# A change to a kernel

A Trainium2 kernel in raw Bass. Each change is traced through the code before it is run; then its result is given, and at the end why.

## The inputs

The reference program's inputs, by name, type and shape:

~~~text
x: float32 [2, 64, 1024]
ctx_4096: float32 [2, 1024, 1024]
L0_xattn_x1_scale: float32 [1]
L0_xattn_x1_zp: float32 [1]
L0_xattn_x2_scale: float32 [1]
L0_xattn_x2_zp: float32 [1]
L0_attn_Wq: float32 [1024, 1024]
L0_attn_Wk: float32 [256, 1024]
L0_attn_Wv: float32 [256, 1024]
L0_attn_Wo: float32 [1024, 1024]
L0_ffn_qweight: int8 [1024, 1024]
L0_ffn_scales: float32 [1024]
L0_ffn_bias: float32 [1024]
L0_ffn_lora_A: float32 [16, 1024]
L0_ffn_lora_B: float32 [1024, 16]
~~~

## The kernel

This version passes the check below.

~~~python
import struct
from contextlib import ExitStack
import concourse.bass as bass
from concourse import mybir
P = 128
B, T, E = 2, 64, 1024
KT = E // P
HALF = 512
HKV, DH = 8, 32
A, R = 2, 4
G = 4
LORA_R = 16
LORA_SCALE = 2.0
EPS = 1e-5
HIGH_BYTE = 0x64
HALF_BASE = 1024.0
HALF_FILL = struct.unpack("<f", bytes([0, HIGH_BYTE, 0, HIGH_BYTE]))[0]
WIDEN = [(0, slice(0, 4)), (0, slice(4, 8)), (1, slice(0, 4)), (1, slice(4, 8))]
FILLS = [(0, 4), (4, 4), (8, 4), (12, 4)]
UNITS = B * KT
WARM_A, WARM_B, WARM_0, WARM_1 = 9, 3, 2, 4
F32 = mybir.dt.float32
F32R = mybir.dt.float32r
BF16 = mybir.dt.bfloat16
F16 = mybir.dt.float16
U8 = mybir.dt.uint8
I8 = mybir.dt.int8
ALU = mybir.AluOpType
ACT = mybir.ActivationFunctionType
AX = mybir.AxisListType
PIECES = [(0, 2), (2, 2), (4, 4)]
OUT_PIECES = [(0, HALF // 2), (HALF // 2, HALF), (HALF + HALF // 2, HALF // 2)]
A_COLS = 2 * LORA_R
WO_PIECES = [(0, 2 * P), (2 * P, 4 * P), (6 * P, 2 * P)]
WO_PAD = 16
def unit(b, k):
    return k * B + b
C_ID, C_COS, C_SIN, C_MASK = 0, P, P + DH, P + 2 * DH
C_ALL = P + 2 * DH + T
S1, S2, Z1, Z2 = range(4)
def build(nc, x, ctx_in, params, consts, wk_in, wv_in, wq_in, wo_in, qwT, aT, bT, bias, scales, out):
    with ExitStack() as es:
        def sb(name, shape, dt):
            return es.enter_context(nc.sbuf_tensor(name, shape, dt))
        def sem(name):
            return es.enter_context(nc.semaphore(name))
        def at(name, address, shape, dt):
            return nc.alloc_sbuf_tensor_at(name, shape, dt, offset=address)
        banks = es.enter_context(nc.psum_tensor("bank", [P, 8 * HALF], F32))
        bank = [banks[:, i * HALF:(i + 1) * HALF] for i in range(8)]
        raw = sb("raw", [P, UNITS * E], F32)
        raw_at = nc.sbuf_base - 4 * UNITS * E
        turned = sb("turned", [P, 4 * E], F32)
        turned_at = nc.sbuf_base - 16 * E
        ctxq = sb("ctxq", [P, UNITS * E], F16)
        ctx_bytes = ctxq[:, :].bitcast(U8).rearrange("p (n two) -> p n two", two=2)
        wq = sb("wq", [P, 2, KT, HALF], F32)
        wq_at = nc.sbuf_base - 4 * KT * E
        wk = sb("wk", [P, KT, R * A * DH], F32)
        wv = sb("wv", [P, KT, R * A * DH], F32)
        cst = sb("cst", [P, C_ALL], F32)
        par = sb("par", [P, 4], F32)
        sc = sb("sc", [P, 9], F32)
        z_u8 = sb("z_u8", [P, 1], U8)
        xs = sb("xs", [P, E], F32)
        x0r = sb("x0r", [P, E], F32)
        x1 = sb("x1", [P, E], F32)
        x1c = sb("x1c", [P, E], F32)
        nrm = sb("nrm", [P, E], F32)
        nT = sb("nT", [P, KT, P], F32)
        y_u8 = sb("y_u8", [P, E], U8)
        warmb = sb("warmb", [P, HALF], BF16)
        q1 = sb("q1", [P, E], BF16)
        q1T = sb("q1T", [P, KT, P], BF16)
        shift_parts = sb("shift_parts", [P, 2, T], F16)
        identb = sb("identb", [P, P], BF16)
        maskb = sb("maskb", [P, G, T], BF16)
        stats = sb("stats", [P, 2, 6], F32)
        mv = sb("mv", [P, 2], F32)
        psum = sb("psum", [P, 3, 3], F32)
        mean = sb("mean", [P, 3], F32)
        sqsum = sb("sqsum", [P, 3], F32)
        rs = sb("rs", [P, 3, 5], F32)
        rot_tab = sb("rot_tab", [P, 2 * DH], F32)
        rowsum = sb("rowsum", [P, 2], F32)
        warm = sb("warm", [P, 1], F32)
        kr = sb("kr", [P, A * R * DH], F32)
        v2 = sb("v2", [P, B, A * R * DH], F32)
        kT = sb("kT", [P, A, P], F32)
        rmax = sb("rmax", [P, A, R, G], F32)
        rsum = sb("rsum", [P, A, R, G], F32)
        rinv = sb("rinv", [P, A, R, G], F32)
        ripS = x0r[:, :].rearrange("p (a i t) -> p a i t", a=A, i=G)
        rinvX = sb("rinvX", [P, A, HALF], F32)
        lora = sb("lora", [P, P], F32R)
        bTs = sb("bTs", [P, E], F32)
        aTs = sb("aTs", [P, KT, LORA_R], F32)
        wo_row = raw[:, 0:KT * (WO_PAD + E)].rearrange("p (k n) -> p k n", k=KT)
        wo, wo_sum = wo_row[:, :, WO_PAD:], wo_row[:, :, WO_PAD - 1]
        late_at = KT * (WO_PAD + E)
        late = raw[:, late_at:UNITS * E]
        qw_words = late[:, 0:2 * E].bitcast(mybir.dt.int32).rearrange("p (k n) -> p k n", k=KT)
        qw8 = late[:, 0:2 * E].bitcast(I8).rearrange("p (k n) -> p k n", k=KT)
        qwa = at("qwa", wq_at, [P, KT, A_COLS + E], F32R)
        aF, qwf = qwa[:, :, 0:A_COLS], qwa[:, :, A_COLS:A_COLS + E]
        n_hi, n_lo = (at(name, raw_at + 4 * (late_at + (2 + j) * E), [P, KT, P], F32R)
                      for j, name in enumerate(("n_hi", "n_lo")))
        dn4 = late[:, 4 * E:4 * E + P]
        bF = at("bF", turned_at + 12 * E, [P, E], F32R)
        scl = late[:, 5 * E:6 * E]
        bia = late[:, 6 * E:7 * E]
        unused = [q1[:, :], q1T[:, :, :].rearrange("p k t -> p (k t)")]
        att = ctxq[:, :].bitcast(F32)
        sS = att[:, 0:2048].rearrange("p (a r i t) -> p a r i t", a=A, r=R, i=G)
        eS = att[:, 2048:4096].rearrange("p (a r i t) -> p a r i t", a=A, r=R, i=G)
        pT = att[:, 4096:6144].rearrange("p (a r m t) -> p a r m t", a=A, r=R, m=2)
        qr = att[:, 6144:7168]
        rot = att[:, 7168:8192]
        qT = turned[:, 0:E].rearrange("p (k t) -> p k t", k=KT)
        cT = turned[:, E:2 * E].rearrange("p (k t) -> p k t", k=KT)
        base = turned[:, 2 * E:3 * E]
        outs = att[:, 0:E]
        sq_out = rot
        ident = cst[:, C_ID:C_ID + P]
        cos, sin = rot_tab[:, 0:DH], rot_tab[:, DH:2 * DH]
        XT = [None, [bank[0], bank[6], bank[1]], [bank[2], bank[3], bank[4]]]
        XP = [bank[2], bank[3]]
        QP, KP, VP = bank[7], bank[5], bank[6]
        KTP, QTP = bank[0], [bank[1], bank[7]]
        SCO = [bank[2], bank[3], bank[4], bank[5]]
        score_pairs = [banks[:, (2 + 2 * j) * HALF:(4 + 2 * j) * HALF].rearrange("p (r n) -> p r n", r=2)
                       for j in range(2)]
        PTP = [bank[2], bank[4]]
        CTP, RIP = [[bank[0], bank[1]], [bank[3], bank[5]]], [bank[6], bank[7]]
        WOP = [bank[0], bank[1], bank[6]]
        FFP = [bank[5], bank[7], bank[1]]
        LDP = bank[0]
        LUP = [bank[6], bank[2]]
        s_par, s_cst, s_x = sem("par_loaded"), sem("ident_loaded"), sem("x_loaded")
        s_tabs = sem("rotary_and_mask_loaded")
        s_ctx = [sem(f"ctx{c}_loaded") for c in range(KT + 1)]
        s_wq = [sem(f"wq{c}_loaded") for c in range(4)]
        s_wk, s_wv = sem("wk_loaded"), sem("wv_loaded")
        s_wo = [sem(f"wo{c}_loaded") for c in range(4)]
        s_qw, s_scl, s_bia = sem("qw_loaded"), sem("scales_loaded"), sem("bias_loaded")
        s_aT, s_bT = sem("aT_loaded"), sem("bT_loaded")
        s_out = sem("out_stored")
        s_warm = sem("warm_ready")
        s_wb = sem("keep_warm_operand_ready")
        s_sc = sem("scalars_step")
        s_cb = sem("bf16_ident_ready")
        s_mb = sem("bf16_mask_ready")
        s_parts = sem("zero_point_rest_split")
        s_bn = sem("bn_stats_done")
        s_mv = sem("mean_var_ready")
        s_var = sem("variance_ready")
        s_sd = sem("deviation_ready")
        s_nw = sem("newton_step")
        s_n0 = sem("x_normed")
        s_y = sem("q1_rounded")
        s_q1 = sem("q1_ready")
        s_row = sem("rowconst_ready")
        s_x0r = sem("x0r_ready")
        s_q1t = sem("q1_transposed")
        s_q1T = sem("q1T_ready")
        s_u8 = sem("ctx_rounded")
        s_u8a = sem("last_ctx_rounded_by_scalar")
        s_fill = [sem(f"high_bytes{c}_filled") for c in range(len(FILLS))]
        s_xp = sem("cross_product_done")
        s_x1 = sem("x1_ready")
        s_mean = sem("mean_ready")
        s_psum = sem("first_sums_added")
        s_cen = sem("centred")
        s_cena = sem("last_piece_centred")
        s_nt = sem("norm_transposed")
        s_nTa = sem("nT_first_half_ready")
        s_nTb = sem("nT_second_half_ready")
        s_sq = sem("squares_summed")
        s_tab = sem("rotation_tables_ready")
        s_q = sem("q_done")
        s_k = sem("k_done")
        s_v = sem("v_done")
        s_v2 = sem("v2_ready")
        s_rp = sem("rotation_products")
        s_rk = sem("rotated")
        s_qt = sem("q_transposed")
        s_qT = sem("qT_ready")
        s_kt = sem("k_transposed")
        s_kT = sem("kT_ready")
        s_s = sem("scores_done")
        s_max = sem("rowmax_ready")
        s_sub = sem("scores_shifted")
        s_exp = sem("exp_ready")
        s_pt = sem("exp_transposed")
        s_pT = sem("pT_ready")
        s_c = sem("attention_done")
        s_sum = sem("rowsum_ready")
        s_inv = sem("rinv_ready")
        s_rX = sem("rinvX_ready")
        s_rt = sem("rinv_transposed")
        s_rip = sem("rinv_transposed_copied")
        s_cT = sem("cT_ready")
        s_o = sem("wo_done")
        s_ws, s_wsv = sem("wo_rows_summed"), sem("first_wo_rows_summed")
        s_x1c = sem("x1_less_mean_ready")
        s_x2 = sem("x2_centred")
        s_x2b = sem("x2_plus_bias")
        s_qwf = sem("qwf_ready")
        s_aF, s_bh, s_bF = sem("aF_parts_ready"), sem("lora_B_high_ready"), sem("bF_parts_ready")
        s_hi, s_lo = sem("n_hi_ready"), sem("n_lo_ready")
        s_dn, s_ldT = sem("lora_down_spread"), sem("lora_down_transposed")
        s_lh, s_lora, s_lu = sem("lora_high_ready"), sem("lora_ready"), sem("lora_up_done")
        s_xl, s_ff, s_t, s_fin = sem("x2_plus_lora"), sem("ffn_done"), sem("scaled_ready"), sem("final_ready")
        block = es.enter_context(nc.Block())
        def halves():
            return [(h, slice(h * HALF, (h + 1) * HALF)) for h in range(2)]
        def ffn_out(j):
            at0 = A_COLS if j == 0 else 0
            return FFP[j][:, at0:at0 + OUT_PIECES[j][1]]
        def wide(piece):
            h, ks = piece
            cols = slice(h * HALF, (h + 1) * HALF)
            return qwf[:, ks, cols], qw8[:, ks, cols]
        def fill(engine, c):
            u0, n = FILLS[c]
            words = ctxq[:, u0 * E:(u0 + n) * E].bitcast(F32)
            engine.memset(words, HALF_FILL).then_inc(s_fill[c], 1)
        @block.sync
        def _(sp):
            sp.dma_start(xs[:, :], x).then_inc(s_x, 16)
            raw_v = raw[:, :].rearrange("p (k b n) -> p k b n", k=KT, b=B)
            for k in range(KT - 1):
                sp.dma_start(raw_v[:, k], ctx_in[k]).then_inc(s_ctx[k], 16)
            for h, cols in halves():
                sp.dma_start(raw_v[:, KT - 1, :, cols], ctx_in[KT - 1][:, :, cols]).then_inc(s_ctx[KT - 1 + h], 16)
            sp.dma_start(cst[:, P:C_ALL], consts[:, P:C_ALL]).then_inc(s_tabs, 16)
            sp.dma_start(wk[:, :, :], wk_in).then_inc(s_wk, 16)
            for c in range(4):
                h, kk = divmod(c, 2)
                ks = slice(4 * kk, 4 * kk + 4)
                sp.dma_start(wq[:, h, ks, :], wq_in[c]).then_inc(s_wq[c], 16)
                if c == 1:
                    sp.dma_start(wv[:, :, :], wv_in).then_inc(s_wv, 16)
            sp.wait_ge(s_u8, UNITS)
            sp.wait_ge(s_u8a, 2)
            for c in range(4):
                sp.dma_start(wo[:, 2 * c:2 * c + 2, :], wo_in[c]).then_inc(s_wo[c], 16)
                if c == 1:
                    sp.dma_start(aTs[:, :, :], aT.rearrange("p (k n) -> p k n", k=KT)).then_inc(s_aT, 16)
                    for j in range(P // LORA_R):
                        sp.dma_start(bTs[j * LORA_R:(j + 1) * LORA_R, :], bT).then_inc(s_bT, 16)
            sp.dma_start(qw_words, qwT.rearrange("(k p) n -> p k n", p=P)).then_inc(s_qw, 16)
            sp.dma_start(bia, bias.partition_broadcast(P)).then_inc(s_bia, 16)
            sp.dma_start(scl, scales.partition_broadcast(P)).then_inc(s_scl, 16)
            for j, (at0, n) in enumerate(OUT_PIECES):
                sp.wait_ge(s_fin, j + 1)
                sp.dma_start(out[:, at0:at0 + n], outs[:, at0:at0 + n]).then_inc(s_out, 16)
            sp.wait_ge(s_out, 16 * len(OUT_PIECES))
        @block.scalar
        def _(act):
            act.dma_start(par[:, :], params).then_inc(s_par, 16)
            act.dma_start(ident, consts[:, C_ID:C_ID + P]).then_inc(s_cst, 16)
            def deviation(i):
                act.wait_ge(s_var, i + 1)
                nc.scalar.activation(rs[:, i, 1:2], rs[:, i, 0:1], ACT.Sqrt).then_inc(s_sd, 1)
            def squares(i):
                if i == 1:
                    act.wait_ge(s_cen, 2)
                    act.wait_ge(s_cena, 1)
                else:
                    act.wait_ge(s_x2, len(WO_PIECES))
                nc.scalar.activation(sq_out, nrm[:, :], ACT.Square, accum_out=sqsum[:, i:i + 1]).then_inc(s_sq, 1)
            def centre_last(i, src):
                act.wait_ge(s_mean, i)
                nc.scalar.activation(nrm[:, HALF:E], src[:, HALF:E], ACT.Identity,
                                     bias=mean[:, i:i + 1]).then_inc(s_cena, 1)
            act.wait_ge(s_warm, 1)
            nc.scalar.activation(warm[:, :], warm[:, :], ACT.Sqrt).then_inc(s_warm, 1)
            deviation(0)
            act.wait_ge(s_y, 1)
            nc.scalar.activation(q1[:, :], y_u8[:, :], ACT.Identity, bias=sc[:, 3:4],
                                 accum_out=rowsum[:, 0:1]).then_inc(s_q1, 1)
            act.wait_ge(s_q1t, 1)
            nc.scalar.activation(q1T[:, :, :], XT[1][0][:, :].bitcast(BF16), ACT.Copy).then_inc(s_q1T, 1)
            act.wait_ge(s_fill[3], 1)
            u = unit(1, KT - 1)
            for h, cols in halves():
                act.wait_ge(s_ctx[KT - 1 + h], 16)
                nc.scalar.activation(ctx_bytes[:, u * E:(u + 1) * E, 0][:, cols], raw[:, u * E:(u + 1) * E][:, cols],
                                     ACT.Identity, scale=sc[:, 1:2], bias=par[:, Z2:Z2 + 1]).then_inc(s_u8a, 1)
            act.wait_ge(s_tabs, 16)
            nc.scalar.activation(maskb[:, :, :], cst[:, C_MASK:C_MASK + T].unsqueeze(1).to_broadcast([P, G, T]),
                                 ACT.Copy).then_inc(s_mb, 1)
            centre_last(1, x1)
            for j, (k, n) in enumerate(PIECES[0:2]):
                act.wait_ge(s_nt, j + 1)
                nc.scalar.activation(nT[:, k:k + n, :], XT[1][j][:, 0:n * P], ACT.Copy).then_inc(s_nTa, 1)
            squares(1)
            deviation(1)
            nc.scalar.activation(warm[:, :], warm[:, :], ACT.Exp).then_inc(s_warm, 1)
            act.wait_ge(s_kt, 1)
            nc.scalar.activation(kT[:, :, :], KTP[:, 0:2 * P], ACT.Copy).then_inc(s_kT, 1)
            def take_queries(a):
                act.wait_ge(s_qt, a + 1)
                nc.scalar.activation(qT[:, 4 * a:4 * a + 4, :], QTP[a][:, :], ACT.Copy).then_inc(s_qT, 1)
            def exponent(a, j):
                act.wait_ge(s_sub, 2 * a + j + 1)
                nc.scalar.activation(eS[:, a, 2 * j:2 * j + 2], sS[:, a, 2 * j:2 * j + 2], ACT.Exp,
                                     scale=float(DH) ** -0.5).then_inc(s_exp, 1)
            def take_pT(a, j):
                act.wait_ge(s_pt, 2 * a + j + 1)
                nc.scalar.activation(pT[:, a, 2 * j:2 * j + 2], PTP[j][:, :], ACT.Copy).then_inc(s_pT, 1)
            def take_inverse(a):
                act.wait_ge(s_rt, a + 1)
                nc.scalar.activation(ripS[:, a], RIP[a][:, :], ACT.Copy).then_inc(s_rip, 1)
            def sum_wo(k):
                act.wait_ge(s_wo[k // 2], 16)
                if k >= 4:
                    act.wait_ge(s_ws, k - 3)
                nc.scalar.activation(unused[k % 2], wo[:, k, :], ACT.Copy,
                                     accum_out=wo_sum[:, k:k + 1]).then_inc(s_ws, 1)
            take_queries(0)
            act.wait_ge(s_v, 1)
            act.wait_ge(s_nw, 8)
            for b in range(B):
                toks = slice(b * T, (b + 1) * T)
                for x in range(2):
                    nc.scalar.activation(v2[x * T:(x + 1) * T, b, :], VP[toks, 0:2 * P], ACT.Copy,
                                         scale=rs[toks, 1, 4:5]).then_inc(s_v2, 1)
            sum_wo(2)
            exponent(0, 0)
            exponent(0, 1)
            take_pT(0, 0)
            take_pT(0, 1)
            take_inverse(0)
            for k in (3, 4, 5):
                sum_wo(k)
            take_queries(1)
            for k in (6, 7):
                sum_wo(k)
            exponent(1, 0)
            exponent(1, 1)
            take_pT(1, 0)
            take_pT(1, 1)
            take_inverse(1)
            nc.scalar.activation(warm[:, :], warm[:, :], ACT.Sqrt).then_inc(s_warm, 1)
            act.wait_ge(s_qw, 16)
            nc.scalar.activation(*wide(WIDEN[3]), ACT.Copy).then_inc(s_qwf, 1)
            for j, (at0, n) in enumerate(WO_PIECES):
                act.wait_ge(s_nt, len(PIECES) + j + 1)
                nc.scalar.activation(n_hi[:, at0 // P:(at0 + n) // P, :], XT[2][j][:, 0:n], ACT.Copy).then_inc(s_hi, 1)
            squares(2)
            act.wait_ge(s_ff, 1)
            nc.scalar.activation(dn4.rearrange("p (c n) -> p c n", c=4),
                                 FFP[0][:, 0:A_COLS].unsqueeze(1).to_broadcast([P, 4, A_COLS]),
                                 ACT.Copy).then_inc(s_dn, 1)
            deviation(2)
            act.wait_ge(s_ldT, 1)
            nc.scalar.activation(lora[:, :], LDP[:, 0:P], ACT.Copy, scale=LORA_SCALE).then_inc(s_lh, 1)
        @block.gpsimd
        def _(pool):
            nc.gpsimd.memset(warmb[:, :], 1.0).then_inc(s_wb, 1)
            for c in (1, 2, 3):
                fill(nc.gpsimd, c)
            pool.wait_ge(s_row, 1)
            nc.gpsimd.tensor_scalar(x0r[:, :], xs[:, :], rowsum[:, 1:2], 0.0, ALU.add, ALU.add).then_inc(s_x0r, 1)
            pool.wait_ge(s_bT, 16 * (P // LORA_R))
            nc.gpsimd.tensor_copy(bF[:, :], bTs[:, :]).then_inc(s_bh, 1)
            pool.wait_ge(s_bh, 1)
            for q in (1, 3):
                rows = slice(q * P // 4, (q + 1) * P // 4)
                nc.gpsimd.tensor_tensor(bF[rows, :], bTs[rows, :], bF[rows, :], ALU.subtract).then_inc(s_bF, 1)
            pool.wait_ge(s_bF, 2)
            pool.wait_ge(s_rk, 3)
            pool.wait_ge(s_aT, 16)
            nc.gpsimd.tensor_copy(aF[:, :, 0:LORA_R], aTs[:, :, :]).then_inc(s_aF, 1)
            pool.wait_ge(s_aF, 1)
            nc.gpsimd.tensor_tensor(aF[:, :, LORA_R:A_COLS], aTs[:, :, :], aF[:, :, 0:LORA_R],
                                    ALU.subtract).then_inc(s_aF, 1)
            pool.wait_ge(s_qw, 16)
            for piece in WIDEN[:3]:
                nc.gpsimd.tensor_copy(*wide(piece)).then_inc(s_qwf, 1)
        @block.vector
        def _(dve):
            nc.vector.memset(warm[:, :], 1.0).then_inc(s_warm, 1)
            fill(nc.vector, 0)
            def newton(i):
                dve.wait_ge(s_sd, i + 1)
                nc.vector.reciprocal(rs[:, i, 2:3], rs[:, i, 1:2]).then_inc(s_nw, 1)
                dve.wait_ge(s_nw, 4 * i + 1)
                nc.vector.scalar_tensor_tensor(out=rs[:, i, 3:4], in0=rs[:, i, 2:3], scalar=rs[:, i, 0:1],
                                               in1=rs[:, i, 2:3], op0=ALU.mult, op1=ALU.mult).then_inc(s_nw, 1)
                dve.wait_ge(s_nw, 4 * i + 2)
                nc.vector.tensor_scalar(rs[:, i, 3:4], rs[:, i, 3:4], -0.5, 1.5, ALU.mult, ALU.add).then_inc(s_nw, 1)
                dve.wait_ge(s_nw, 4 * i + 3)
                nc.vector.tensor_tensor(rs[:, i, 4:5], rs[:, i, 3:4], rs[:, i, 2:3], ALU.mult).then_inc(s_nw, 1)
                dve.wait_ge(s_nw, 4 * i + 4)
            def centre(i, src, pieces):
                total = psum[:, i, 0:1]
                dve.wait_ge(s_x1, pieces)
                nc.vector.tensor_scalar(mean[:, i:i + 1], total, psum[:, i, pieces - 1:pieces], -1.0 / E,
                                        ALU.add, ALU.mult).then_inc(s_mean, 1)
                dve.wait_ge(s_mean, i)
                for k, n in PIECES[0:2]:
                    nc.vector.tensor_scalar(nrm[:, k * P:(k + n) * P], src[:, k * P:(k + n) * P], mean[:, i:i + 1],
                                            None, ALU.add).then_inc(s_cen, 1)
            def x2_centred(j):
                at0, n = WO_PIECES[j]
                cols = slice(at0, at0 + n)
                skip = 1 if j == 0 else 0
                dve.wait_ge(s_o, j + 1)
                nc.vector.tensor_tensor(nrm[:, cols], WOP[j][:, skip:skip + n], x1c[:, cols], ALU.add).then_inc(s_x2, 1)
            def split_low(j):
                k, n = WO_PIECES[j][0] // P, WO_PIECES[j][1] // P
                dve.wait_ge(s_hi, j + 1)
                nc.vector.tensor_tensor(n_lo[:, k:k + n, :], XT[2][j][:, 0:n * P].rearrange("p (k t) -> p k t", k=n),
                                        n_hi[:, k:k + n, :], ALU.subtract).then_inc(s_lo, 1)
            def variance(i):
                dve.wait_ge(s_sq, i)
                nc.vector.tensor_scalar(rs[:, i, 0:1], sqsum[:, i:i + 1], 1.0 / E, EPS,
                                        ALU.mult, ALU.add).then_inc(s_var, 1)
            dve.wait_ge(s_x, 16)
            for h, cols in halves():
                nc.vector.bn_stats(stats[:, h, :], xs[:, cols]).then_inc(s_bn, 1)
            dve.wait_ge(s_bn, 2)
            nc.vector.bn_aggr(mv[:, :], stats[:, :, :].rearrange("p a b -> p (a b)")).then_inc(s_mv, 1)
            dve.wait_ge(s_mv, 1)
            nc.vector.tensor_scalar(rs[:, 0, 0:1], mv[:, 1:2], EPS, None, ALU.add).then_inc(s_var, 1)
            dve.wait_ge(s_par, 16)
            nc.vector.reciprocal(sc[:, 0:2], par[:, S1:S2 + 1])
            nc.vector.tensor_copy(z_u8[:, :], par[:, Z1:Z1 + 1])
            nc.vector.tensor_tensor(sc[:, 2:3], par[:, S1:S1 + 1], par[:, S2:S2 + 1], ALU.mult)
            nc.vector.tensor_scalar(sc[:, 4:5], par[:, Z2:Z2 + 1], HALF_BASE, None, ALU.add).then_inc(s_sc, 1)
            dve.wait_ge(s_sc, 1)
            nc.vector.tensor_scalar(sc[:, 3:4], z_u8[:, :], -1.0, None, ALU.mult)
            nc.vector.tensor_scalar(sc[:, 6:7], sc[:, 4:5], sc[:, 2:3], -1.0, ALU.mult, ALU.mult).then_inc(s_sc, 1)
            dve.wait_ge(s_sc, 2)
            nc.vector.tensor_tensor(sc[:, 8:9], par[:, Z1:Z1 + 1], sc[:, 3:4], ALU.add).then_inc(s_sc, 1)
            dve.wait_ge(s_sc, 3)
            nc.vector.tensor_scalar(sc[:, 5:6], sc[:, 8:9], -1.0, None, ALU.mult)
            nc.vector.tensor_scalar(sc[:, 7:8], sc[:, 6:7], sc[:, 8:9], -float(E), ALU.mult, ALU.mult).then_inc(s_sc, 1)
            newton(0)
            nc.vector.tensor_scalar(nrm[:, :], xs[:, :], mv[:, 0:1], rs[:, 0, 4:5],
                                    ALU.subtract, ALU.mult).then_inc(s_n0, 1)
            dve.wait_ge(s_sc, 4)
            dve.wait_ge(s_n0, 1)
            nc.vector.tensor_scalar(y_u8[:, :], nrm[:, :], sc[:, 0:1], par[:, Z1:Z1 + 1],
                                    ALU.mult, ALU.add).then_inc(s_y, 1)
            dve.wait_ge(s_cst, 16)
            nc.vector.tensor_copy(identb[:, :], ident).then_inc(s_cb, 1)
            def quantise(u, cols):
                src = raw[:, u * E:(u + 1) * E]
                to = ctx_bytes[:, u * E:(u + 1) * E, 0]
                nc.vector.tensor_scalar(to[:, cols], src[:, cols], sc[:, 1:2], par[:, Z2:Z2 + 1],
                                        ALU.mult, ALU.add).then_inc(s_u8, 1)
            rest = sc[:, 5:6].to_broadcast([P, T])
            nc.vector.tensor_copy(shift_parts[:, 0, :], rest).then_inc(s_parts, 1)
            dve.wait_ge(s_parts, 1)
            nc.vector.tensor_tensor(shift_parts[:, 1, :], rest, shift_parts[:, 0, :], ALU.subtract).then_inc(s_parts, 1)
            for k in range(KT - 1):
                dve.wait_ge(s_ctx[k], 16)
                if k == 1:
                    dve.wait_ge(s_q1, 1)
                    nc.vector.tensor_scalar(rowsum[:, 1:2], rowsum[:, 0:1], sc[:, 6:7], sc[:, 7:8],
                                            ALU.mult, ALU.add).then_inc(s_row, 1)
                if k % 2 == 0:
                    dve.wait_ge(s_fill[k // 2], 1)
                for b in range(B):
                    quantise(unit(b, k), slice(0, E))
            for h, cols in halves():
                dve.wait_ge(s_ctx[KT - 1 + h], 16)
                quantise(unit(0, KT - 1), cols)
            dve.wait_ge(s_x0r, 1)
            for h, cols in halves():
                dve.wait_ge(s_xp, h + 1)
                nc.vector.scalar_tensor_tensor(out=x1[:, cols], in0=XP[h][:, :], scalar=sc[:, 2:3],
                                               in1=x0r[:, cols], op0=ALU.mult, op1=ALU.add,
                                               accum_out=psum[:, 1, h:h + 1]).then_inc(s_x1, 1)
            centre(1, x1, 2)
            dve.wait_ge(s_nt, 3)
            nc.vector.tensor_copy(nT[:, 4:8, :], XT[1][2][:, :].rearrange("p (k t) -> p k t", k=4)).then_inc(s_nTb, 1)
            variance(1)
            newton(1)
            dve.wait_ge(s_tabs, 16)
            nc.vector.tensor_scalar(rot_tab[:, :], cst[:, C_COS:C_COS + 2 * DH], rs[:, 1, 4:5], None,
                                    ALU.mult).then_inc(s_tab, 1)
            def rotate(n, src, dst, tmp, heads):
                s4 = src.rearrange("p (h d) -> p h d", d=DH)
                d3 = dst.rearrange("p (h d) -> p h d", d=DH)
                t3 = tmp.rearrange("p (h d) -> p h d", d=DH)
                hd = DH // 2
                nc.vector.tensor_tensor(d3, s4, cos.unsqueeze(1).to_broadcast([P, heads, DH]), ALU.mult)
                nc.vector.tensor_tensor(t3[:, :, 0:hd], s4[:, :, hd:DH],
                                        sin[:, 0:hd].unsqueeze(1).to_broadcast([P, heads, hd]), ALU.mult)
                nc.vector.tensor_tensor(t3[:, :, hd:DH], s4[:, :, 0:hd],
                                        sin[:, hd:DH].unsqueeze(1).to_broadcast([P, heads, hd]),
                                        ALU.mult).then_inc(s_rp, 1)
                dve.wait_ge(s_rp, n + 1)
                nc.vector.tensor_tensor(dst, dst, tmp, ALU.add).then_inc(s_rk, 1)
            dve.wait_ge(s_tab, 1)
            dve.wait_ge(s_k, 1)
            rotate(0, KP[:, 0:2 * P], kr[:, :], rot[:, HALF:HALF + 2 * P], 8)
            dve.wait_ge(s_q, 1)
            rotate(1, QP[:, :], qr[:, 0:HALF], rot[:, 0:HALF], 16)
            dve.wait_ge(s_wo[0], 16)
            for k in range(2):
                nc.vector.tensor_reduce(wo_sum[:, k:k + 1], wo[:, k, :], AX.X, ALU.add).then_inc(s_wsv, 1)
            def shift(a, j):
                n = 2 * a + j + 1
                dve.wait_ge(s_s, a + 1)
                s4 = score_pairs[j][:, :, 0:2 * P].rearrange("p r (i t) -> p r i t", i=G)
                top = rmax[:, a, 2 * j:2 * j + 2]
                nc.vector.tensor_reduce(top, s4, AX.X, ALU.max).then_inc(s_max, 1)
                dve.wait_ge(s_max, n)
                nc.vector.tensor_tensor(sS[:, a, 2 * j:2 * j + 2], s4, top.unsqueeze(3).to_broadcast([P, 2, G, T]),
                                        ALU.subtract).then_inc(s_sub, 1)
            def inverse_sums(a):
                for j in range(2):
                    dve.wait_ge(s_exp, 2 * a + j + 1)
                    nc.vector.tensor_reduce(rsum[:, a, 2 * j:2 * j + 2], eS[:, a, 2 * j:2 * j + 2], AX.X,
                                            ALU.add).then_inc(s_sum, 1)
                dve.wait_ge(s_sum, 2 * a + 2)
                nc.vector.reciprocal(rinv[:, a], rsum[:, a]).then_inc(s_inv, 1)
                dve.wait_ge(s_inv, a + 1)
                by_head = rinv[:, a].rearrange("p r i -> p i r").unsqueeze(3).to_broadcast([P, G, R, DH])
                nc.vector.tensor_copy(rinvX[:, a, :].rearrange("p (i r d) -> p i r d", i=G, d=DH),
                                      by_head).then_inc(s_rX, 1)
            def normalise(a):
                dve.wait_ge(s_c, a + 1)
                dve.wait_ge(s_rip, a + 1)
                for x in range(2):
                    nc.vector.tensor_tensor(cT[:, 4 * a + x:4 * a + 4:2, :],
                                            CTP[a][x][:, 0:2 * P].rearrange("p (m t) -> p m t", m=2),
                                            ripS[:, a, x:G:2, :], ALU.mult).then_inc(s_cT, 1)
            shift(0, 0)
            shift(0, 1)
            inverse_sums(0)
            normalise(0)
            dve.wait_ge(s_q, 2)
            rotate(2, QP[:, :], qr[:, HALF:E], rot[:, HALF:E], 16)
            shift(1, 0)
            shift(1, 1)
            inverse_sums(1)
            normalise(1)
            dve.wait_ge(s_o, 1)
            nc.vector.tensor_scalar(mean[:, 2:3], WOP[0][:, 0:1], -1.0 / E, mean[:, 1:2],
                                    ALU.mult, ALU.add).then_inc(s_mean, 1)
            dve.wait_ge(s_mean, 2)
            nc.vector.tensor_scalar(x1c[:, :], x1[:, :], mean[:, 2:3], None, ALU.add).then_inc(s_x1c, 1)
            dve.wait_ge(s_x1c, 1)
            x2_centred(0)
            x2_centred(1)
            def residual(x2_pieces, c0, c1):
                dve.wait_ge(s_x2, x2_pieces)
                nc.vector.scalar_tensor_tensor(out=base[:, c0:c1], in0=nrm[:, c0:c1], scalar=mean[:, 2:3],
                                               in1=bia[:, c0:c1], op0=ALU.subtract, op1=ALU.add).then_inc(s_x2b, 1)
            split_low(0)
            dve.wait_ge(s_bia, 16)
            residual(2, 0, 6 * P)
            x2_centred(2)
            split_low(1)
            split_low(2)
            residual(3, 6 * P, E)
            variance(2)
            newton(2)
            low = slice(P // 2, P)
            dve.wait_ge(s_lh, 1)
            nc.vector.scalar_tensor_tensor(out=lora[low, :], in0=LDP[low, 0:P], scalar=LORA_SCALE, in1=lora[low, :],
                                           op0=ALU.mult, op1=ALU.subtract).then_inc(s_lora, 1)
            def scaled(j):
                at0, n = OUT_PIECES[j]
                cols = slice(at0, at0 + n)
                dve.wait_ge(s_ff, j + 1)
                nc.vector.scalar_tensor_tensor(out=outs[:, cols], in0=ffn_out(j), scalar=rs[:, 2, 4:5],
                                               in1=scl[:, cols], op0=ALU.mult, op1=ALU.mult).then_inc(s_t, 1)
            def final(j):
                at0, n = OUT_PIECES[j]
                cols = slice(at0, at0 + n)
                dve.wait_ge(s_t, j + 1)
                dve.wait_ge(s_xl, 1 if at0 + n <= HALF else 2)
                nc.vector.tensor_tensor(outs[:, cols], outs[:, cols], base[:, cols], ALU.add).then_inc(s_fin, 1)
            def add_lora(h):
                cols = slice(h * HALF, (h + 1) * HALF)
                dve.wait_ge(s_x2b, h + 1)
                dve.wait_ge(s_lu, h + 1)
                nc.vector.scalar_tensor_tensor(out=base[:, cols], in0=LUP[h][:, :], scalar=rs[:, 2, 4:5],
                                               in1=base[:, cols], op0=ALU.mult, op1=ALU.add).then_inc(s_xl, 1)
            dve.wait_ge(s_scl, 16)
            scaled(0)
            add_lora(0)
            add_lora(1)
            final(0)
            for j in (1, 2):
                scaled(j)
                final(j)
        @block.tensor
        def _(pe):
            def keep_warm(n, spare):
                for _ in range(n):
                    nc.tensor.matmul(spare[:, 0:HALF], warmb[:, 0:P], warmb[:, :], start=True, stop=True)
            pe.wait_ge(s_wb, 1)
            pe.wait_ge(s_bn, 2)
            keep_warm(WARM_A, bank[7])
            pe.wait_ge(s_cb, 1)
            pe.wait_ge(s_q1, 1)
            q1p = XT[1][0][:, :].bitcast(BF16)
            for k in range(KT):
                last = nc.tensor.transpose(q1p[:, k * P:(k + 1) * P], q1[:, k * P:(k + 1) * P], identb[:, :])
            last.then_inc(s_q1t, 1)
            keep_warm(WARM_B, bank[7])
            pe.wait_ge(s_q1T, 1)
            pe.wait_ge(s_parts, 2)
            def cross(k, h):
                for n, lhsT in enumerate((lambda toks: shift_parts[:, 0, :], lambda toks: shift_parts[:, 1, :],
                                          lambda toks: q1T[:, k, toks])):
                    for b in range(B):
                        toks = slice(b * T, (b + 1) * T)
                        at0 = unit(b, k) * E + h * HALF
                        last = nc.tensor.matmul(XP[h][toks, :], lhsT(toks), ctxq[:, at0:at0 + HALF],
                                                start=(k == 0 and n == 0), stop=(k == KT - 1 and n == 2))
                if k == KT - 1:
                    last.then_inc(s_xp, 1)
            for k in range(KT - 2):
                pe.wait_ge(s_u8, B * (k + 1))
                for h in range(2):
                    cross(k, h)
            keep_warm(WARM_0, bank[6])
            pe.wait_ge(s_u8, B * (KT - 1))
            for h in range(2):
                cross(KT - 2, h)
                pe.wait_ge(s_u8, B * (KT - 1) + 1 + h)
                pe.wait_ge(s_u8a, 1 + h)
                cross(KT - 1, h)
            pe.wait_ge(s_cst, 16)
            keep_warm(WARM_1, bank[6])
            def transpose_centred():
                for j, (k, n) in enumerate(PIECES):
                    if j < 2:
                        pe.wait_ge(s_cen, j + 1)
                    else:
                        pe.wait_ge(s_cena, 1)
                    for m in range(n):
                        last = nc.tensor.transpose(XT[1][j][:, m * P:(m + 1) * P], nrm[:, (k + m) * P:(k + m + 1) * P],
                                                   ident)
                    last.then_inc(s_nt, 1)
            def project(dst, weight, k0, k1):
                for k in range(k0, k1):
                    last = nc.tensor.matmul(dst, nT[:, k, :], weight(k), start=(k == 0), stop=(k == KT - 1))
                return last
            def open_scores(r):
                nc.tensor.matmul(SCO[r][:, 0:2 * P], identb[:, :], maskb[:, :, :].rearrange("p i t -> p (i t)"),
                                 start=True, stop=False, skip_group_check=True)
            def queries(a, k0, k1):
                return project(QP[:, :], lambda k: wq[:, a, k, :], k0, k1)
            def transpose_queries(a):
                for i in range(G):
                    last = nc.tensor.transpose(QTP[a][:, i * P:(i + 1) * P],
                                               qr[:, (4 * a + i) * P:(4 * a + i + 1) * P], ident)
                last.then_inc(s_qt, 1)
            def scores(a):
                for pair in range(2):
                    for i in range(G):
                        for b in range(B):
                            for r in range(2 * pair, 2 * pair + 2):
                                rows, toks = slice(r * DH, (r + 1) * DH), slice(b * T, (b + 1) * T)
                                last = nc.tensor.matmul(SCO[r][toks, i * T:(i + 1) * T], qT[rows, 4 * a + i, toks],
                                                        kT[rows, a, toks], start=False, stop=True,
                                                        skip_group_check=True)
                last.then_inc(s_s, 1)
            def transpose_exp(a, j):
                pe.wait_ge(s_exp, 2 * a + j + 1)
                for r in range(2):
                    for m in range(2):
                        block = eS[:, a, 2 * j + r, 2 * m:2 * m + 2].rearrange("p x t -> p (x t)")
                        last = nc.tensor.transpose(PTP[j][:, (2 * r + m) * P:(2 * r + m + 1) * P], block, ident)
                last.then_inc(s_pt, 1)
            def attend(a):
                pe.wait_ge(s_pT, 2 * a + 2)
                for b in range(B):
                    toks = slice(b * T, (b + 1) * T)
                    for r in range(R):
                        heads = slice(a * P + r * DH, a * P + (r + 1) * DH)
                        for x in range(2):
                            rows = slice(x * T, (x + 1) * T)
                            dst = CTP[a][x][r * DH:(r + 1) * DH, 0:2 * P].rearrange("p (m t) -> p m t", m=2)
                            last = nc.tensor.matmul(dst[:, :, toks], v2[rows, b, heads], pT[rows, a, r, :, toks],
                                                    start=(b == 0), stop=True, skip_group_check=True)
                last.then_inc(s_c, 1)
            def transpose_inverse(a):
                pe.wait_ge(s_rX, a + 1)
                for i in range(G):
                    last = nc.tensor.transpose(RIP[a][:, i * P:(i + 1) * P], rinvX[:, a, i * P:(i + 1) * P], ident)
                last.then_inc(s_rt, 1)
            def output(a, j, k0, k1):
                at0, n = WO_PIECES[j]
                row0 = WO_PAD + at0
                if j == 0:
                    pe.wait_ge(s_wsv, 2)
                    pe.wait_ge(s_ws, 4 * a + 2)
                    row0, n = row0 - 1, n + 1
                for i in range(k0, k1):
                    k = 4 * a + (0, 2, 1, 3)[i]
                    if a == 1 and j == 0 and i in (0, 2):
                        pe.wait_ge(s_cT, 3 + i // 2)
                    last = nc.tensor.matmul(WOP[j][:, 0:n], cT[:, k, :], wo_row[:, k, row0:row0 + n],
                                            start=(k == 0), stop=(k == KT - 1))
                if 4 * a + k1 == KT:
                    last.then_inc(s_o, 1)
            def transpose_x2(j):
                k, n = WO_PIECES[j][0] // P, WO_PIECES[j][1] // P
                pe.wait_ge(s_x2, j + 1)
                for m in range(n):
                    last = nc.tensor.transpose(XT[2][j][:, m * P:(m + 1) * P], nrm[:, (k + m) * P:(k + m + 1) * P],
                                               ident)
                last.then_inc(s_nt, 1)
            pe.wait_ge(s_mb, 1)
            for h in range(2):
                pe.wait_ge(s_x1, h + 1)
                open_scores(h)
            transpose_centred()
            pe.wait_ge(s_wk, 16)
            for j, (k, n) in enumerate(PIECES[0:2]):
                pe.wait_ge(s_nTa, j + 1)
                project(KP[:, 0:2 * P], lambda k: wk[:, k, :], k, k + n)
            pe.wait_ge(s_nTb, 1)
            project(KP[:, 0:2 * P], lambda k: wk[:, k, :], 4, KT).then_inc(s_k, 1)
            pe.wait_ge(s_wq[0], 16)
            queries(0, 0, 4)
            pe.wait_ge(s_wq[1], 16)
            queries(0, 4, KT).then_inc(s_q, 1)
            pe.wait_ge(s_rk, 1)
            for a in range(A):
                last = nc.tensor.transpose(KTP[:, a * P:(a + 1) * P], kr[:, a * P:(a + 1) * P], ident)
            last.then_inc(s_kt, 1)
            pe.wait_ge(s_wv, 16)
            project(VP[:, 0:2 * P], lambda k: wv[:, k, :], 0, KT).then_inc(s_v, 1)
            pe.wait_ge(s_rk, 2)
            transpose_queries(0)
            pe.wait_ge(s_wq[2], 16)
            queries(1, 0, 1)
            for r in (2, 3):
                open_scores(r)
            pe.wait_ge(s_kT, 1)
            pe.wait_ge(s_qT, 1)
            scores(0)
            queries(1, 1, 4)
            transpose_exp(0, 0)
            pe.wait_ge(s_wq[3], 16)
            queries(1, 4, 5)
            transpose_exp(0, 1)
            queries(1, 5, 6)
            transpose_inverse(0)
            pe.wait_ge(s_v2, 2 * B)
            attend(0)
            queries(1, 6, KT).then_inc(s_q, 1)
            pe.wait_ge(s_cT, 2)
            for c in range(2):
                pe.wait_ge(s_wo[c], 16)
            output(0, 1, 0, 2)
            output(0, 2, 0, 1)
            pe.wait_ge(s_rk, 3)
            transpose_queries(1)
            for r in range(R):
                open_scores(r)
            output(0, 2, 1, 2)
            pe.wait_ge(s_qT, 2)
            scores(1)
            output(0, 1, 2, 4)
            output(0, 2, 2, 3)
            transpose_exp(1, 0)
            output(0, 2, 3, 4)
            transpose_exp(1, 1)
            output(0, 0, 0, 2)
            transpose_inverse(1)
            attend(1)
            output(0, 0, 2, 4)
            for c in (2, 3):
                pe.wait_ge(s_wo[c], 16)
            output(1, 0, 0, 4)
            output(1, 1, 0, 4)
            transpose_x2(0)
            output(1, 2, 0, 2)
            transpose_x2(1)
            output(1, 2, 2, 4)
            def product(n, src, j, k0, k1):
                at0, cols = OUT_PIECES[j]
                first = at0 if j == 0 else at0 + A_COLS
                width = cols + A_COLS if j == 0 else cols
                for k in range(k0, k1):
                    last = nc.tensor.matmul(FFP[j][:, 0:width], src[:, k, :], qwa[:, k, first:first + width],
                                            start=(n == 0 and k == 0), stop=(n == 1 and k == KT - 1))
                if n == 1 and k1 == KT:
                    last.then_inc(s_ff, 1)
            pe.wait_ge(s_qwf, 4)
            pe.wait_ge(s_aF, 2)
            pe.wait_ge(s_hi, 2)
            product(0, n_hi, 0, 0, 4)
            transpose_x2(2)
            product(0, n_hi, 0, 4, 6)
            pe.wait_ge(s_lo, 2)
            product(1, n_lo, 0, 0, 6)
            pe.wait_ge(s_hi, 3)
            product(0, n_hi, 0, 6, KT)
            pe.wait_ge(s_lo, 3)
            product(1, n_lo, 0, 6, KT)
            product(0, n_hi, 1, 0, 2)
            pe.wait_ge(s_dn, 1)
            nc.tensor.transpose(LDP[:, 0:P], dn4, ident).then_inc(s_ldT, 1)
            product(0, n_hi, 1, 2, 6)
            pe.wait_ge(s_bF, 2)
            pe.wait_ge(s_lora, 1)
            for h, cols in halves():
                nc.tensor.matmul(LUP[h][:, :], lora[:, :], bF[:, cols], start=True, stop=True).then_inc(s_lu, 1)
            product(0, n_hi, 1, 6, KT)
            product(1, n_lo, 1, 0, KT)
            product(0, n_hi, 2, 0, KT)
            product(1, n_lo, 2, 0, KT)
def _rope_tables(np):
    f = np.float32
    inv = (f(1.0) / f(500000.0) ** (np.arange(0, DH, 2, dtype=f) / f(DH))).astype(f)
    wavelen = f(2.0 * np.pi) / inv
    ctx_len, hi, lo, factor = 2048, 4.0, 1.0, 32.0
    cut_lo, cut_hi = ctx_len / hi, ctx_len / lo
    base = np.where(wavelen > cut_hi, inv / f(factor), inv).astype(f)
    smooth = (f(ctx_len) / wavelen - f(lo)) / f(hi - lo)
    smoothed = (f(1.0) - smooth) * base / f(factor) + smooth * base
    medium = ~(wavelen < cut_hi) & ~(wavelen > cut_lo)
    inv = np.where(medium, smoothed, base).astype(f)
    ang = np.arange(T, dtype=f)[:, None] * inv[None, :]
    c, s = np.cos(ang).astype(f), np.sin(ang).astype(f)
    return np.concatenate([c, c], 1), np.concatenate([-s, s], 1)
def kernel(**inputs):
    import numpy as _np
    import concourse.bacc as _bacc
    from concourse import mybir as _mybir
    from concourse.bass_utils import run_bass_kernel_spmd as _run
    f = _np.float32
    cos, sin = _rope_tables(_np)
    mask = _np.where(_np.tril(_np.ones((T, T), bool)), f(0), f(-1e30)).astype(f)
    consts = _np.concatenate([_np.eye(P, dtype=f)] + [_np.tile(t, (B, 1)) for t in (cos, sin, mask)], 1)
    def rows(n):
        return _np.asarray(inputs[n])
    params = _np.stack([_np.broadcast_to(rows("L0_xattn_" + n).reshape(1), (P,))
                        for n in ("x1_scale", "x2_scale", "x1_zp", "x2_zp")], 1)
    perm = _np.arange(E).reshape(A, R, G, DH).transpose(0, 2, 1, 3).reshape(-1)
    def by_tile(w):
        return w.reshape(KT, P, -1).transpose(1, 0, 2)
    arrays = {
        "x": rows("x").reshape(P, E),
        "ctx": rows("ctx_4096").reshape(B, KT, P, E).transpose(1, 2, 0, 3),
        "params": params,
        "consts": consts,
        "wk": by_tile(rows("L0_attn_Wk").T),
        "wv": by_tile(rows("L0_attn_Wv").T),
        "wq": rows("L0_attn_Wq")[perm].T.reshape(2, 4, P, 2, HALF).transpose(3, 0, 2, 1, 4).reshape(4, P, 4, HALF),
        "wo": rows("L0_attn_Wo").T[perm].reshape(4, 2, P, E).transpose(0, 2, 1, 3),
        "qwT": _np.ascontiguousarray(rows("L0_ffn_qweight").T).view(_np.int32),
        "aT": rows("L0_ffn_lora_A").T.reshape(KT, P, LORA_R).transpose(1, 0, 2).reshape(P, KT * LORA_R),
        "bT": rows("L0_ffn_lora_B").T,
        "bias": rows("L0_ffn_bias").reshape(E),
        "scales": rows("L0_ffn_scales").reshape(E),
    }
    arrays = {k + "_dram": _np.ascontiguousarray(v) for k, v in arrays.items()}
    nc = _bacc.Bacc("TRN2", target_bir_lowering=False, num_devices=1)
    args = [nc.dram_tensor(k, v.shape, _mybir.dt.from_np(v.dtype), kind="ExternalInput").ap()
            for k, v in arrays.items()]
    out = nc.dram_tensor("out_dram", (P, E), F32, kind="ExternalOutput").ap()
    build(nc, *args, out)
    r = _run(nc, [arrays], core_ids=[0])
    return r.results[0]["out_dram"].reshape(B, T, E)
~~~

## The check

Each version is built for the chip and then run in the instruction-level simulator with its race detector on. The run must end, and the outputs must be finite and agree with the reference within bounds. A version can fail by a data race, a semaphore race, a deadlock, NaN or inf, wrong values, a read of memory that it has not written, or a refusal by the build. The simulator fills memory that was never written with NaN and refuses most reads of bytes that still belong to an earlier tile.

## Change 1, to the kernel above

~~~diff
--- before.py
+++ after.py
@@ -29,6 +29,7 @@
 ACT = mybir.ActivationFunctionType
 AX = mybir.AxisListType
 PIECES = [(0, 2), (2, 2), (4, 4)]
+LAST_PIECES = [slice(0, HALF), slice(HALF, HALF + 2 * P), slice(HALF + 2 * P, E)]
 OUT_PIECES = [(0, HALF // 2), (HALF // 2, HALF), (HALF + HALF // 2, HALF // 2)]
 A_COLS = 2 * LORA_R
 WO_PIECES = [(0, 2 * P), (2 * P, 4 * P), (6 * P, 2 * P)]
@@ -138,7 +139,7 @@
         LUP = [bank[6], bank[2]]
         s_par, s_cst, s_x = sem("par_loaded"), sem("ident_loaded"), sem("x_loaded")
         s_tabs = sem("rotary_and_mask_loaded")
-        s_ctx = [sem(f"ctx{c}_loaded") for c in range(KT + 1)]
+        s_ctx = [sem(f"ctx{c}_loaded") for c in range(KT - 1 + len(LAST_PIECES))]
         s_wq = [sem(f"wq{c}_loaded") for c in range(4)]
         s_wk, s_wv = sem("wk_loaded"), sem("wv_loaded")
         s_wo = [sem(f"wo{c}_loaded") for c in range(4)]
@@ -214,6 +215,9 @@
         block = es.enter_context(nc.Block())
         def halves():
             return [(h, slice(h * HALF, (h + 1) * HALF)) for h in range(2)]
+        def xp_piece(j):
+            h, c0 = divmod(LAST_PIECES[j].start, HALF)
+            return XP[h][:, c0:c0 + LAST_PIECES[j].stop - LAST_PIECES[j].start]
         def ffn_out(j):
             at0 = A_COLS if j == 0 else 0
             return FFP[j][:, at0:at0 + OUT_PIECES[j][1]]
@@ -231,8 +235,8 @@
             raw_v = raw[:, :].rearrange("p (k b n) -> p k b n", k=KT, b=B)
             for k in range(KT - 1):
                 sp.dma_start(raw_v[:, k], ctx_in[k]).then_inc(s_ctx[k], 16)
-            for h, cols in halves():
-                sp.dma_start(raw_v[:, KT - 1, :, cols], ctx_in[KT - 1][:, :, cols]).then_inc(s_ctx[KT - 1 + h], 16)
+            for j, cols in enumerate(LAST_PIECES):
+                sp.dma_start(raw_v[:, KT - 1, :, cols], ctx_in[KT - 1][:, :, cols]).then_inc(s_ctx[KT - 1 + j], 16)
             sp.dma_start(cst[:, P:C_ALL], consts[:, P:C_ALL]).then_inc(s_tabs, 16)
             sp.dma_start(wk[:, :, :], wk_in).then_inc(s_wk, 16)
             for c in range(4):
@@ -241,8 +245,8 @@
                 sp.dma_start(wq[:, h, ks, :], wq_in[c]).then_inc(s_wq[c], 16)
                 if c == 1:
                     sp.dma_start(wv[:, :, :], wv_in).then_inc(s_wv, 16)
-            sp.wait_ge(s_u8, UNITS)
-            sp.wait_ge(s_u8a, 2)
+            sp.wait_ge(s_u8, B * (KT - 1) + len(LAST_PIECES))
+            sp.wait_ge(s_u8a, len(LAST_PIECES))
             for c in range(4):
                 sp.dma_start(wo[:, 2 * c:2 * c + 2, :], wo_in[c]).then_inc(s_wo[c], 16)
                 if c == 1:
@@ -284,8 +288,8 @@
             nc.scalar.activation(q1T[:, :, :], XT[1][0][:, :].bitcast(BF16), ACT.Copy).then_inc(s_q1T, 1)
             act.wait_ge(s_fill[3], 1)
             u = unit(1, KT - 1)
-            for h, cols in halves():
-                act.wait_ge(s_ctx[KT - 1 + h], 16)
+            for j, cols in enumerate(LAST_PIECES):
+                act.wait_ge(s_ctx[KT - 1 + j], 16)
                 nc.scalar.activation(ctx_bytes[:, u * E:(u + 1) * E, 0][:, cols], raw[:, u * E:(u + 1) * E][:, cols],
                                      ACT.Identity, scale=sc[:, 1:2], bias=par[:, Z2:Z2 + 1]).then_inc(s_u8a, 1)
             act.wait_ge(s_tabs, 16)
@@ -396,7 +400,8 @@
                 nc.vector.tensor_tensor(rs[:, i, 4:5], rs[:, i, 3:4], rs[:, i, 2:3], ALU.mult).then_inc(s_nw, 1)
                 dve.wait_ge(s_nw, 4 * i + 4)
             def centre(i, src, pieces):
-                total = psum[:, i, 0:1]
+                total = psum[:, 0, 0:1]
+                dve.wait_ge(s_psum, 1)
                 dve.wait_ge(s_x1, pieces)
                 nc.vector.tensor_scalar(mean[:, i:i + 1], total, psum[:, i, pieces - 1:pieces], -1.0 / E,
                                         ALU.add, ALU.mult).then_inc(s_mean, 1)
@@ -467,16 +472,19 @@
                     dve.wait_ge(s_fill[k // 2], 1)
                 for b in range(B):
                     quantise(unit(b, k), slice(0, E))
-            for h, cols in halves():
-                dve.wait_ge(s_ctx[KT - 1 + h], 16)
+            for j, cols in enumerate(LAST_PIECES):
+                dve.wait_ge(s_ctx[KT - 1 + j], 16)
                 quantise(unit(0, KT - 1), cols)
             dve.wait_ge(s_x0r, 1)
-            for h, cols in halves():
-                dve.wait_ge(s_xp, h + 1)
-                nc.vector.scalar_tensor_tensor(out=x1[:, cols], in0=XP[h][:, :], scalar=sc[:, 2:3],
+            for j, cols in enumerate(LAST_PIECES):
+                dve.wait_ge(s_xp, j + 1)
+                nc.vector.scalar_tensor_tensor(out=x1[:, cols], in0=xp_piece(j), scalar=sc[:, 2:3],
                                                in1=x0r[:, cols], op0=ALU.mult, op1=ALU.add,
-                                               accum_out=psum[:, 1, h:h + 1]).then_inc(s_x1, 1)
-            centre(1, x1, 2)
+                                               accum_out=psum[:, 1, j:j + 1]).then_inc(s_x1, 1)
+                if j == 1:
+                    dve.wait_ge(s_x1, 2)
+                    nc.vector.tensor_tensor(psum[:, 0, 0:1], psum[:, 1, 0:1], psum[:, 1, 1:2], ALU.add).then_inc(s_psum, 1)
+            centre(1, x1, 3)
             dve.wait_ge(s_nt, 3)
             nc.vector.tensor_copy(nT[:, 4:8, :], XT[1][2][:, :].rearrange("p (k t) -> p k t", k=4)).then_inc(s_nTb, 1)
             variance(1)
@@ -610,14 +618,15 @@
             keep_warm(WARM_B, bank[7])
             pe.wait_ge(s_q1T, 1)
             pe.wait_ge(s_parts, 2)
-            def cross(k, h):
+            def cross(k, h, c0=0, c1=HALF):
                 for n, lhsT in enumerate((lambda toks: shift_parts[:, 0, :], lambda toks: shift_parts[:, 1, :],
                                           lambda toks: q1T[:, k, toks])):
                     for b in range(B):
                         toks = slice(b * T, (b + 1) * T)
                         at0 = unit(b, k) * E + h * HALF
-                        last = nc.tensor.matmul(XP[h][toks, :], lhsT(toks), ctxq[:, at0:at0 + HALF],
-                                                start=(k == 0 and n == 0), stop=(k == KT - 1 and n == 2))
+                        last = nc.tensor.matmul(XP[h][toks, c0:c1], lhsT(toks), ctxq[:, at0 + c0:at0 + c1],
+                                                start=(k == 0 and n == 0),
+                                                stop=(k == KT - 1 and n == 2 and c1 == HALF))
                 if k == KT - 1:
                     last.then_inc(s_xp, 1)
             for k in range(KT - 2):
@@ -626,11 +635,13 @@
                     cross(k, h)
             keep_warm(WARM_0, bank[6])
             pe.wait_ge(s_u8, B * (KT - 1))
-            for h in range(2):
-                cross(KT - 2, h)
-                pe.wait_ge(s_u8, B * (KT - 1) + 1 + h)
-                pe.wait_ge(s_u8a, 1 + h)
-                cross(KT - 1, h)
+            for j, cols in enumerate(LAST_PIECES):
+                h, c0 = divmod(cols.start, HALF)
+                if c0 == 0:
+                    cross(KT - 2, h)
+                pe.wait_ge(s_u8, B * (KT - 1) + 1 + j)
+                pe.wait_ge(s_u8a, 1 + j)
+                cross(KT - 1, h, c0, c0 + cols.stop - cols.start)
             pe.wait_ge(s_cst, 16)
             keep_warm(WARM_1, bank[6])
             def transpose_centred():
@@ -715,7 +726,7 @@
                 last.then_inc(s_nt, 1)
             pe.wait_ge(s_mb, 1)
             for h in range(2):
-                pe.wait_ge(s_x1, h + 1)
+                pe.wait_ge(s_x1, 1 + 2 * h)
                 open_scores(h)
             transpose_centred()
             pe.wait_ge(s_wk, 16)
~~~

### Trace

1. The diff, hunk by hunk:
- `LAST_PIECES` = columns 0:512, 512:768, 768:1024.
- `s_ctx` grows to 7 + 3 = 10 semaphores.
- New `xp_piece(j)` gives slices of `XP` (banks 2 and 3).
- Sync: three loads for the last context tile; the waits on `s_u8` and `s_u8a` change before `wo` overwrites `raw`.
- Scalar: three roundings of unit (1, 7), counting `s_u8a`.
- `centre`: `total` becomes `psum[:, 0, 0:1]`, with a new wait on `s_psum`.
- Vector: three roundings of unit (0, 7), three `x1` pieces, one add into `psum[:, 0, 0:1]`, and `centre(1, x1, 3)`.
- Tensor: `cross` takes `c0, c1`; the last loop runs over three pieces; `stop` depends on `c1`.
- Tensor: the `open_scores` waits become `1 + 2 * h`.

2. Loads. For k = 0..6 the semaphores are `s_ctx[0..6]`; the pieces use `s_ctx[7]`, `[8]`, `[9]`. The list has exactly ten. Each gets a single 16, and the DMA page of the Trainium skill gives the full 16 as the sign that all the data has landed. Both consumers wait 16 on the same index before they read the same columns. Columns 0:512, 512:768 and 768:1024 cover 0:1024 with no gap.

3. Could `wo` overwrite `raw` before the last rounding has read it? DVE increments `s_u8` 7 × 2 = 14 times and then 3 times, making 17. Sync waits `B * (KT - 1) + len(LAST_PIECES)` = 14 + 3 = 17. ACT reaches 3 on `s_u8a`, and sync waits 3. The old `UNITS` = 16 would have been one short, but the line was changed. The overwrite is ordered.

4. PE waits. For j = 0, 1, 2 PE waits `s_u8` at 15, 16, 17 and `s_u8a` at 1, 2, 3. Each is incremented by one engine in order. `divmod(0, 512)` = (0, 0), `divmod(512, 512)` = (1, 0), `divmod(768, 512)` = (1, 256). So `cross(6, h)` runs at j = 0 for h = 0 and at j = 1 for h = 1, once each. The column arguments are (0, 512), (0, 256), (256, 512). `at0 + c0` reads ctxq columns already rounded and filled; `s_fill[3]` is awaited by DVE at k = 6 and by ACT before its roundings.

5. Accumulation flags. `start` holds only at k = 0, n = 0, where `c0, c1` have the full-width defaults. At k = 7 all matmuls accumulate onto set bits, so the partial-width writes add to the right columns. `stop` is true for j = 0 and j = 2 and false for j = 1. Columns 0:256 of bank 3 therefore never receive a matmul with the stop flag, yet DVE reads them. The PSUM page says `last_mm` has no observable hardware effect and permits a synchronised read of a partial sum, so the values are complete after the j = 1 matmuls.

6. The sums. `psum` is `[P, 3, 3]`, so column j = 2 exists. `accum_out` writes `psum[:, 1, 0]`, `[1, 1]`, `[1, 2]`. After j = 1, `dve.wait_ge(s_x1, 2)` covers the first two, then the add writes `psum[:, 0, 0:1]` and `s_psum` becomes 1. `centre` waits `s_psum` 1 and `s_x1` 3, then forms (S0 + S1 + S2) × (-1/1024). The only call is `centre(1, x1, 3)`, so row 0 is always written first. `s_psum` was already declared and has no other user. All operands are fp32 SBUF columns in all 128 partitions, legal for VectorE. The mean is right.

7. `s_x1` readers. Its values are 1, 2, 3. PE waits 1 before `open_scores(0)` in bank 2 and 3 before `open_scores(1)` in bank 3. With the old wait of 2 the second would have overwritten columns 256:512 before DVE read them; 3 covers both reads. ACT's `centre_last` waits `s_mean` 1, which follows `s_x1` 3.

8. Now the reads of `XP` against PE writes. `xp_piece(0)` = bank 2, 0:512; `xp_piece(1)` = bank 3, 0:256; `xp_piece(2)` = bank 3, 256:512. `last.then_inc(s_xp, 1)` fires after each k = 7 call. Piece 0: DVE waits `s_xp` 1 and reads bank 2 while PE may write bank 3. Different banks, so it is harmless.

9. Piece 1: DVE waits `s_xp` 2 and reads bank 3, columns 0:256, on all 128 partitions. What holds PE away from bank 3? After the second increment PE waits `s_u8` 17 and `s_u8a` 3, then issues six matmuls into `XP[1][toks, 256:512]`, bank 3, on partitions 0:64 and 64:128. Neither wait concerns DVE's `x1` read. The 17th `s_u8` comes from a rounding that DVE issues before all its `x1` pieces, so it is available earlier. `s_u8a` 3 comes from ACT, which has no link to `s_x1`.

10. In the other direction, could DVE be held until PE finishes? Its wait is `s_xp` ≥ 2, while the third call supplies 3. The first `x1` piece only delays it. PE has no wait on `s_x1` until `open_scores`. So the read of bank 3 and the last six matmuls are unordered in both directions.

11. Do disjoint columns save it? The PSUM page of the Trainium skill says that a TensorE write and a VectorE access to one bank and the same 32-partition quadrant collide even at disjoint columns, with wrong read data and a hardware error. All four quadrants are shared here. In the starting code the only `s_xp` overlap was bank 2 read against bank 3 written, and `open_scores(1)` waited for both reads. The split creates the conflict.

12. Overlap is also plausible in time: both the third PE call and DVE's first `x1` piece begin soon after the final roundings. The third call is six matmuls of 256 columns, while DVE reaches its bank 3 read after one 512-column operation.

13. Weighing: counts, sums, coverage and the reuse of `raw` all hold, and no cyclic wait appears. The forecast fault is the unordered DVE read of bank 3, columns 0:256, against PE writes to bank 3, columns 256:512. The remaining doubt is whether the detector counts disjoint columns of one bank; the check names PSUM bank conflicts among data races.

Verdict before the run: it fails with a data race (chance of passing: 20 in 100).

### Result

The version failed with a data race.

~~~text
PsumBankConflict: PSUM bank conflict (core 0): DVE READ(bank) and the earlier PE WRITE(bank) both use PSUM bank 3, partitions 0-31, and nothing orders them: the earlier instruction is PE instruction #123 and engine DVE is only synchronized with PE instructions through #118.
Prior Instruction I-587 :  PE Matmult out=[dt.float32@bank_set+1792:[[4096, 64], [1, 256]]] in=[dt.float16@ctxq_set+15104:[[16384, 128], [1, 256]], dt.bfloat16@q1T_set+896:[[1024, 128], [1, 64]]] start_tensor_calc=False stop_tensor_calc=True tile_size=(128, 64) tile_position=(0, 0) 
Current Instruction I-299 : DVE TensorScalarPtr wait:S[cross_product_done]>=2 out=[dt.float32@x1_set+512:[[1024, 128], [1, 256]], dt.float32@psum_set+4:[[9, 128], [1, 1]]] in=[dt.float32@bank_set+1536:[[4096, 128], [1, 256]], dt.float32@sc_set+2:[[9, 128], [1, 1]], dt.float32@x0r_set+512:[[1024, 128], [1, 256]]] op0=AluOpType.mult reverse0=False op1=AluOpType.add reverse1=False apply_transpose=False is_tensor_scalar_addr=False is_scalar_tensor_tensor=True is_tensor_tensor_scan=False negate_second_output=False  update:S[x1_ready]++1
~~~

## Trying a fix

Step 9 found this fault: PE #123 writes bank 3 from column 256 (offset 1792 = 3 × 512 + 256), while DVE I-299, held only by cross_product_done >= 2, is ordered through #118. DVE's reads of bank 3 must wait for the third count.

~~~diff
--- before.py
+++ after.py
@@ -478,5 +478,5 @@
             dve.wait_ge(s_x0r, 1)
             for j, cols in enumerate(LAST_PIECES):
-                dve.wait_ge(s_xp, j + 1)
+                dve.wait_ge(s_xp, 1 if j == 0 else 3)
                 nc.vector.scalar_tensor_tensor(out=x1[:, cols], in0=xp_piece(j), scalar=sc[:, 2:3],
                                                in1=x0r[:, cols], op0=ALU.mult, op1=ALU.add,
~~~

The third `s_xp` increment is on the last bank 3 product, so both reads of bank 3 follow every write there, and the stop flag too. Piece 0 still reads bank 2 after count 1. PE's third call waits only on roundings that DVE issues earlier and on ACT, so no cycle forms. `open_scores(1)` still waits for `s_x1` 3. The remaining risk is a fault hidden behind this one, perhaps a group check on columns 0:256. Chance of passing: 90 in 100.

The patched version passed the check.

The run confirms that the wait orders the bank 3 reads; nothing was run on a chip. The patch cures the fault but gives up the overlap of DVE's second `x1` piece with PE's third call, and count 2 is left without a waiter. "must wait for the third count" is too strong for the order of the two accesses alone: PE could wait `s_x1` 2 before that call, but DVE would then read columns 0:256 before that call's stop flag, which the run does not test. "every write there" holds for the cross products; `open_scores(1)` writes bank 3 later.

## Why change 1 failed

The PSUM page of the Trainium skill decides the case: two engines on one bank and 32-partition quadrant collide even at disjoint columns. Before the change, `dve.wait_ge(s_xp, h + 1)` let DVE read bank 3 only after its last cross matmul. On a chip an overlap of the two risks a collision error and mostly wrong data for the reader; this kernel was not run on one.

The trace in hindsight. The forecast was right. Steps 9 and 10 decided it, and step 11 supplied the bank rule.

Step 7 is false where it says that the second `open_scores` "would have overwritten columns 256:512". `SCO[r][:, 0:2 * P]` covers columns 0:256 of bank 3, which DVE has already read when `s_x1` is 2. The old wait of 2 would have left a bank conflict with the third read, not an overwrite of its columns. The wait of 3 orders both reads, as the step says.

Step 13 is also false where it says that the check names PSUM bank conflicts among data races: the printed check names a data race and does not mention PSUM banks. The failing run settles the doubt of that step: the checker counts disjoint columns of one bank. Step 5 left the stop flag open for columns 0:256 at the early read. In the patched version the read follows the third call, whose flag is true but whose columns are 256:512, so columns 0:256 still get no flagged cross product before the read. The check passed that read; its run does not test a read before the third call.

To carry over. When one PSUM bank's accumulation is split into column pieces that another engine reads early, check that the later pieces' matmuls are ordered against that read. Disjoint columns do not separate two engines in the same bank and quadrant.
